# A change to a kernel

A Trainium2 kernel in raw Bass. Each change is traced through the code before it is run; then its result is given, and at the end why.

## The inputs

From the reference program:

~~~python
kernel_name = 'mk_xattn_seq_d4_seqx_r4_90f5fc'
~~~

The reference program's inputs, by name, type and shape:

~~~text
x: float32 [8, 256, 512]
ctx_2048: float32 [8, 256, 512]
mask_Bx1x2048_bf1: bool [8, 1, 512]
mask_BxS2_ik0: int32 [8, 256]
mask_Bx1xSxS2_ff0: float32 [8, 1, 256, 256]
L0_xattn_Wq: float32 [256, 256]
L0_xattn_bq: float32 [256]
L0_xattn_Wk: float32 [256, 256]
L0_xattn_bk: float32 [256]
L0_xattn_Wv: float32 [256, 256]
L0_xattn_bv: float32 [256]
L1_xattn_q_w: float32 [512, 512]
L1_xattn_q_b: float32 [512]
L1_xattn_kv_w: float32 [512, 1024]
L1_xattn_kv_b: float32 [1024]
L1_xattn_out_w: float32 [512, 512]
L1_xattn_out_b: float32 [512]
L1_xattn_postnorm_w: float32 [512]
L1_xattn_mlp_w1: float32 [512, 2048]
L1_xattn_mlp_b1: float32 [2048]
L1_xattn_mlp_w2: float32 [2048, 512]
L1_xattn_mlp_b2: float32 [512]
L2_xattn_Wq: float32 [512, 512]
L2_xattn_bq: float32 [512]
L2_xattn_Wk: float32 [512, 128]
L2_xattn_bk: float32 [128]
L2_xattn_Wv: float32 [512, 128]
L2_xattn_bv: float32 [128]
L2_xattn_Wo: float32 [512, 512]
L2_xattn_bo: float32 [512]
L2_xattn_gamma: float32 [512]
L2_xattn_beta: float32 [512]
L3_xattn_Wq: float32 [256, 256]
L3_xattn_Wk: float32 [256, 256]
L3_xattn_Wv: float32 [256, 256]
L3_xattn_Wo: float32 [256, 256]
L3_xattn_ln_q_g: float32 [256]
L3_xattn_ln_q_b: float32 [256]
L3_xattn_ln_kv_g: float32 [256]
L3_xattn_ln_kv_b: float32 [256]
L3_xattn_ffn_ln_g: float32 [256]
L3_xattn_ffn_ln_b: float32 [256]
L3_xattn_W1: float32 [256, 512]
L3_xattn_b1: float32 [512]
L3_xattn_W2: float32 [512, 256]
L3_xattn_b2: float32 [256]
~~~

## The kernel

This version passes the check below. Parts that the changes do not touch are left out, as marked.

~~~python
import numpy as np
import concourse.bass as bass
from concourse import mybir
from contextlib import ExitStack
COLS = [("bq0", 2), ("bk0", 2), ("qb1", 4), ("kb1", 4), ("pn1", 4), ("mb1", 16), ("bq2", 4), ("bk2", 1),
        ("gkv3", 2), ("bkv3", 2), ("gf3", 2), ("bf3", 2), ("b13", 4), ("b23", 2)]
ROWS = [("bv0", 256), ("vb1", 512), ("ob1", 512), ("mb2", 512), ("bv2", 128), ("bo2", 512), ("g2", 512), ("be2", 512),
        ("gq3", 256), ("bq3", 256)]
B, HALVES = 8, 2
NEG = 1e30
class Engine:
    def __init__(self, sem):
        self.ops, self.sem, self.n, self.seen = [], sem, 0, {}
    def wait(self, *tokens):
        for t in tokens:
            if t is None:
                continue
            if isinstance(t, list):
                self.wait(*t)
                continue
            sem, value = t
            if self.seen.get(id(sem), 0) < value:
                self.seen[id(sem)] = value
                self.ops.append(lambda e, s=sem, v=value: e.wait_ge(s, v))
    def do(self, f, *waits):
        self.wait(*waits)
        self.n += 1
        self.ops.append(lambda e: f(e).then_inc(self.sem, 1))
        return (self.sem, self.n)
    def quiet(self, f, *waits):
        self.wait(*waits)
        self.ops.append(f)
    def last(self):
        return (self.sem, self.n) if self.n else None
# ... lines 35 to 37 left out
class Dma(Engine):
    def __init__(self, sems, engine=None):
# ... lines 40 to 43 left out
    def go(self, out, in_, *waits):
        i = self.k % len(self.sems)
        self.k += 1
        s = self.sems[i]
        if self.count[i]:
            self.wait((s, self.count[i]))
        self.wait(*waits)
        self.count[i] += 16
        self.ops.append(lambda e: e.dma_start(out, in_).then_inc(s, 16))
        return (s, self.count[i])
# ... lines 54 to 81 left out
def build_program(nc, I, out, batches=B):
    fp32, bf16, u8, i32 = mybir.dt.float32, mybir.dt.bfloat16, mybir.dt.uint8, mybir.dt.int32
    ALU, ACT, AX = mybir.AluOpType, mybir.ActivationFunctionType, mybir.AxisListType
    ctx = ExitStack()
    with ctx:
        sem = lambda n: ctx.enter_context(nc.semaphore(n))
        pe, act, dve, pool = Engine(sem("s_pe")), Engine(sem("s_act")), Engine(sem("s_dve")), Engine(sem("s_pool"))
        sp = Dma([sem(f"s_dma{i}") for i in range(48)])
        pq = Dma([sem(f"s_pdma{i}") for i in range(16)], pool)
        aq = Dma([sem(f"s_adma{i}") for i in range(16)], act)
        PS = ctx.enter_context(nc.psum_tensor("PS", [128, 8, 512], fp32))
# ... lines 93 to 103 left out
        sb_of = lambda c, layer="": (lambda n, shape, dt=fp32: c.enter_context(nc.sbuf_tensor(layer + n, shape, dt)))
        sbg = sb_of(ctx)
# ... lines 106 to 127 left out
        for e in (act, dve):
            e.wait(t_cols)
        pe.wait(t_id, t_ones, t_idb)
# ... lines 131 to 136 left out
        def barrier(moved=None):
            tokens = [x.last() for x in (pe, act, dve, pool)] + (transfers() if moved is None else moved)
            for x in (pe, act, dve, pool, sp):
                x.wait(*tokens)
        def load_rows(sb, names):
            r = {}
            for n in names:
# ... lines 144 to 146 left out
                dve.wait(sp.go(t[:, :], I["rows"][0:1, a:a + w].broadcast_to([128, w])))
            return r
        loaded = {}
        def load_w(sb, name, k, n, chunk=None):
            t = sb("w_" + name, [128, k, n])
            loaded[name] = []
            for c in range(0, n, chunk or n):
                x = slice(c, c + (chunk or n))
                loaded[name].append(aq.go(t[:, :, x], I[name].rearrange("(k p) n -> p k n", p=128)[:, :, x]))
            return t
        def project(bank, lo, hi, pairs, *waits):
            pe.wait(bank.free, *waits)
            for i, (l, r) in enumerate(pairs[:-1]):
                pe.quiet(lambda e, l=l, r=r, i=i: e.matmul(bank.t[:, lo:hi], l, r, start=(i == 0), stop=False,
                                                           skip_group_check=True))
# ... lines 162 to 171 stand in the diff
            d1 = dve.do(lambda e: e.tensor_copy(T[1], f), d0)
            d2 = pool.do(lambda e: e.tensor_tensor(T[2], f, T[1], ALU.subtract), d1)
            F.free = [d2]
            return [t_F, d1, d2]
        def stack(dst, free, T, t_T, scr, parts, nt, d, cols_):
            view = scr.t[0:128 * 3 * nt * cols_].rearrange("(i n p q) -> i n p q", i=3, n=nt, p=128)
            w = sp.go(view.rearrange("i n p q -> p i n q"), T, t_T, scr.free)
            ready = []
            for rows, i in parts:
                ready.append(sp.go(rows, view[i].rearrange("n (h d) q -> d (n h) q", d=d), w, free))
            scr.free = ready
            return w, ready
        def stack_rows(free, T, t_T, scr, parts):
            view = scr.t[0:128 * 3 * 512].rearrange("(i d h q) -> i d h q", i=3, d=16, h=8)
            w = [sp.go(view[i].rearrange("d h q -> h d q"), T[:, i, :], t_T[i], scr.free) for i in range(3)]
            ready = []
            for rows, i, n, same in parts:
                src = view[i:i + 1].broadcast_to([n, 16, 8, 512]) if same else view[i:i + n].rearrange("i d h q -> (i d) h q")
# ... lines 190 to 192 left out
        def transposes(dsts, srcs, bank, *waits):
            pe.wait(bank.free, *waits)
# ... lines 195 to 197 left out
        def maxima_rows(M, t_M, nh, nqt, SP, MT, Q):
# ... lines 199 to 202 left out
            b_ = dve.do(lambda e: e.scalar_tensor_tensor(out=r[:, :, :], in0=m[:, :, :], scalar=-1.0, in1=m3[:, 0], op0=ALU.mult,
# ... lines 204 to 207 left out
            def turn():
                bank = bankA.next()
                pe.wait(bank.free, d_)
# ... lines 211 to 224 left out
        class Sums:
# ... lines 226 to 235 left out
            def put(self, d, at, src, t):
                x = sp.go(d.t[0][at[0]:at[1], at[2]:at[3]], src, t, d.free)
# ... lines 238 to 241 left out
            def fetch(self, d):
                d.s = self.small.next()
                d.fetched = sp.go(d.s.t[:, :], self.dense(d.t[0]), d.tokens, d.s.free)
            def invert(self, d):
                s = d.s
                b_ = dve.do(lambda e: e.reciprocal(s.t[:, :], s.t[:, :]), d.fetched)
                c_ = sp.go(self.dense(d.t[1]), s.t[:, :], b_)
                s.free = [c_]
                d.tokens = [c_]
# ... lines 251 to 269 stand in the diff
            pass
        tail = []
        def pipeline(items, a0, a1, a2, c, p, spans=((0.0, 0.9), (0.0, 0.8), (0.05, 0.8), (0.0, 1.0), (0.0, 1.0)),
                     keep=False, begin=nop):
            n = len(items)
            stages = (a0, a1, a2, c, p)
            first = 0 if a0 else 1
            for i in range(first, n + 4):
                lists = []
                for s, (f, span) in enumerate(zip(stages, spans)):
                    k = i - s
                    if f is None:
# ... lines 282 to 309 left out
        def attend(it, heads, nkt, w, scale, Pring, lhs, vones, spread=4, bankS=bankS):
            steps = []
            pend = []
            def scores(h):
                def f():
# ... lines 315 to 317 left out
                    for c0 in range(0, nkt, per):
                        bank = bankC.next()
                        pe.wait(bank.free, it.t_rows, it.st.ready, it.t_stack)
# ... lines 321 to 336 left out
            def values(g, kt):
                def f():
                    four = pend[4 * g:4 * g + 4]
                    if kt == 0:
                        it.bv = bankV if vones else bankVV.next()
                        pe.wait(it.bv.free)
                    bv = it.bv
                    pe.wait(*[P.ready for _, P in four], it.t_V)
                    if vones:
                        pe.wait(bankS.free if kt == 0 else None)
# ... lines 347 to 379 left out
        def layer0():
            with ExitStack() as lc:
# ... lines 382 to 388 left out
                T = Ring([Slot(sb(f"T{i}", [128, 3, 512], bf16)) for i in range(2)])
                F = Ring([Slot(sb(f"F{i}", [128, 512])[:, :]) for i in range(2)])
# ... lines 391 to 402 left out
                sm = sb("sm", [128, 16])
# ... lines 404 to 406 left out
                def a1(it):
# ... lines 408 to 411 left out
                    def load():
                        s.X, s.C, s.mk8, s.mk, s.mb = X.next(), C.next(), MK8.next(), MK.next(), MB.next()
                        s.tX = pq.go(s.X.t[:, :, :], I["x"][it.b].rearrange("(n p) t -> p n t", p=128), s.X.free)
                        s.tC = pq.go(s.C.t[:, :, :], I["ctx"][it.b].rearrange("(n p) t -> p n t", p=128), s.C.free)
                        t8 = pq.go(s.mk8.t[:, :], I["mask0"][it.b].broadcast_to([128, 512]), s.mk8.free)
                        s.tmk = dve.do(lambda e: e.tensor_copy(s.mk.t[:, :], s.mk8.t[:, :]), t8, s.mk.free)
                        s.tmb = dve.do(lambda e: e.tensor_scalar(s.mb.t[:, :], s.mk.t[0:1, :], -1.0, NEG, ALU.add, ALU.mult),
# ... lines 419 to 421 left out
                    def qk(w, wn, src, tsrc, bias, scr, parts):
                        hold = {}
                        def f():
                            bank, Tn, Fn = bankA.next(), T.next(), F.next()
# ... lines 426 to 433 stand in the diff
                            tk = split3([Tn.t[:, i, :] for i in range(3)], Fn, a)
                            wr, ready = stack_rows(it.st.free, Tn.t, tk, scr.next(), parts)
                            Tn.free = wr
                            it.t_stack += ready
                        return [f, (g, 0.04)]
                    def vproj(tp):
                        def f():
                            bank = bankA.next()
                            for k in range(2):
                                tt = 2 * tp + k
                                t = project(bank, 128 * k, 128 * k + 128,
                                            [(s.C.t[:, c, tt * 128:tt * 128 + 128], wv[:, c, it.h * 128:it.h * 128 + 128])
                                             for c in range(2)], s.tC, loaded["WvT0"])
# ... lines 447 to 450 left out
                            for k in range(2):
                                src = bank.t[:, 128 * k:128 * k + 128].rearrange("p (h d) -> p h d", d=16)
# ... lines 453 to 474 left out
                def a2(it):
                    QS, KS = it.st.t
                    steps = []
                    tk = []
                    def smax(h, qt):
                        def f():
                            bank = bankA.next()
                            t = pe.do(lambda e: e.matmul(bank.t[:, :], QS[0:97, h, qt * 128:qt * 128 + 128], KS[0:97, h, :],
                                                         start=True, stop=True), bank.free, it.t_stack, it.st.ready)
                            d = dve.do(lambda e: e.tensor_reduce(it.m.t[:, qt, h:h + 1], bank.t[:, :], AX.X, ALU.max), t, it.m.free)
                            bank.free = [d]
                            tk.append(d)
                            it.last_s = t
# ... lines 488 to 542 left out
                    def f1(n):
                        def f():
                            a = dve.do(lambda e: e.tensor_tensor_reduce(
                                out=Xt[:, n, :], in0=Xt[:, n, :], in1=mk[:, :], scale=1.0, scalar=0.0, op0=ALU.mult,
                                op1=ALU.add, accum_out=sm[:, n:n + 1]), s.tX, s.tmk, dve.last(), act.last(), pool.last(), s.xread)
                            b_ = act.do(lambda e: e.activation(o[:, n, :], Xt[:, n, :], ACT.Square,
                                                               accum_out=sm[:, 2 + n:3 + n]), a, OUT.free, act.last())
                            s.d = [b_] if n == 0 else s.d + [b_]
                            if n == 1:
                                s.n = dve.do(lambda e: e.tensor_reduce(sm[:, 4:5], mk[:, :], AX.X, ALU.add))
                        return f
                    def f2():
                        t = dve.do(lambda e: e.reciprocal(sm[:, 5:6], sm[:, 4:5]), s.n)
                        t = dve.do(lambda e: e.tensor_scalar(sm[:, 6:10], sm[:, 0:4], sm[:, 5:6], None, ALU.mult), t, s.d)
                        t1 = dve.do(lambda e: e.tensor_tensor(sm[:, 10:12], sm[:, 6:8], sm[:, 6:8], ALU.mult), t)
                        t2 = dve.do(lambda e: e.tensor_tensor(sm[:, 12:14], sm[:, 8:10], sm[:, 10:12], ALU.subtract), t1)
                        s.t3 = dve.do(lambda e: e.tensor_scalar(sm[:, 12:14], sm[:, 12:14], 0.0, 1e-5, ALU.max, ALU.add), t2)
                    def f3(n):
                        def f():
                            if n == 0:
                                s.te, s.tm, s.t4, s.rf = {}, {}, {}, []
                            m, x, y = me[:, n, :], ex[:, n, :], o[:, n, :]
                            s.tm[n] = dve.do(lambda e: e.tensor_tensor(m, m, RB.t[:, n, :], ALU.mult), s.t_me, s.t_rb)
                            t2 = pool.do(lambda e: e.tensor_tensor(x, x, RB.t[:, n, :], ALU.mult), s.t_me, s.t_rb)
                            s.rf += [s.tm[n], t2]
                            if n == 1:
                                RB.free = s.rf
                            t = dve.do(lambda e: e.tensor_tensor(y, m, m, ALU.mult), s.tm[n], s.d)
                            s.te[n] = [t, t2]
                        return f
                    def f3b(n):
                        def f():
                            x, y = ex[:, n, :], o[:, n, :]
                            t = dve.do(lambda e: e.tensor_tensor(x, x, y, ALU.subtract), s.te[n])
                            s.te[n] = dve.do(lambda e: e.tensor_scalar(x, x, 0.0, None, ALU.max), t)
                            if n == 1:
                                s.t4 = act.do(lambda e: e.activation(ex[:, :, :], ex[:, :, :], ACT.Sqrt), list(s.te.values()))
                                s.t5 = act.do(lambda e: e.activation(sm[:, 14:16], sm[:, 12:14], ACT.Sqrt), s.t3)
# ... lines 581 to 595 left out
                        def f():
                            x = Xt[:, n, :]
                            q = pool if n else dve
                            a = q.do(lambda e: e.tensor_tensor(x, x, me[:, n, :], ALU.add), s.last[n], s.tm[n])
                            s.last[n] = q.do(lambda e: e.tensor_tensor(o[:, n, :], x, mk[:, :], ALU.mult), a)
                            if n == 0:
                                last = list(s.last.values())
                                s.X.free = s.mk.free = s.me.free = last
                                OUT.free = [sp.go(x1[it.b].rearrange("(n p) t -> p n t", p=128), o[:, :, :], last)]
# ... lines 605 to 614 left out
        def layer1a():
            with ExitStack() as lc:
# ... lines 617 to 633 left out
                F = Ring([Slot(sb(f"F{i}", [128, 512])) for i in range(2)])
# ... lines 635 to 643 left out
                sm = sb("sm", [128, 4])
# ... lines 645 to 650 left out
                def a1(it):
# ... lines 652 to 656 left out
                    def load():
# ... lines 658 to 669 left out
                        def f():
                            bank = bankA.next()
                            t = transposes([bank.t[:, q * 128:q * 128 + 128] for q in range(4)],
                                           [s.L.t[:, tt, q * 128:q * 128 + 128] for q in range(4)], bank, s.tL)
                            a = act.do(lambda e: e.activation(s.H.t[:, :, 256 + tt * 128:384 + tt * 128],
                                                              bank.t[:, :].rearrange("p (a b) -> p a b", a=4), ACT.Copy),
                                       t, s.H.free)
                            bank.free = [a]
                            s.tH.append(a)
                        return f
                    def qk(w, wn, bias, dsts, T, scr, nc_, lo):
                        hold = {"tk": []}
                        def f(o):
                            og = 2 * it.h + o
                            if o == 0:
                                hold["T"] = T.next()
                                for x in (act, dve, pool):
                                    x.wait(hold["T"].free)
                            Tn = hold["T"]
                            bank, Fn = bankA.next(), F.next()
                            t = project(bank, 0, nc_, [(w[:, c, og * 128:og * 128 + 128], s.H.t[:, c, lo:lo + nc_])
# ... lines 691 to 698 stand in the diff
                            Tn, (Fn, Fv, a) = hold["T"], hold[o]
                            hold["tk"].append(split3([Tn.t[:, i, o, :] for i in range(3)], Fv, a))
                            Fn.free = Fv.free
                            if o == 1:
                                wr, ready = stack(None, it.st.free, Tn.t[:, :, :, :], hold["tk"], scr.next(),
                                                  [(d[32 * r:32 * r + 32, :, :], i) for d, order in dsts for r, i in enumerate(order)],
                                                  2, 32, nc_)
                                Tn.free = [wr]
# ... lines 707 to 709 left out
                        def f():
                            bank = bankA.next()
                            t = project(bank, 0, 256, [(s.H.t[:, c, tt * 128:tt * 128 + 128],
                                                        wv[:, c, it.h * 256:it.h * 256 + 256]) for c in range(4)], s.tH, loaded["v_w1"])
                            d = dve.do(lambda e: e.tensor_tensor(it.vv.t[:, tt, :], bank.t[:, 0:256],
                                                                 rows["vb1"][:, it.h * 256:it.h * 256 + 256], ALU.add),
                                       t, it.vv.free)
                            bank.free = [d]
                            it.t_V.append(d)
                            s.H.free = [t]
# ... lines 720 to 731 left out
                def a2(it):
                    QA, QB, KA, KB = it.st.t
                    tk = []
                    def smax(h, qt):
                        def f():
                            bank = bankA.next()
                            t = pe.do(lambda e: e.matmul(bank.t[:, :], QA[0:97, h, qt * 128:qt * 128 + 128], KA[0:97, h, :],
                                                         start=True, stop=True), bank.free, it.t_stack, it.st.ready)
                            d = dve.do(lambda e: e.tensor_reduce(it.m.t[:, qt, h:h + 1], bank.t[:, :], AX.X, ALU.max), t, it.m.free)
                            bank.free = [d]
                            tk.append(d)
# ... lines 743 to 768 left out
                def p(it):
                    s = it.s
                    def fet():
                        sums.fetch(it.sums)
                    def inv():
                        sums.invert(it.sums)
                    def spread():
# ... lines 776 to 784 left out
                    def f0():
# ... lines 786 to 788 left out
                    def f1():
                        s.sq, s.banks = [], []
                        L, j = s.L.t, s.at.t.rearrange("p (a b) q -> p a (b q)", a=2)
# ... lines 792 to 796 left out
                        for tt, (bank, t1) in enumerate(s.banks):
                            a = dve.do(lambda e, tt=tt, bank=bank: e.tensor_tensor(L[:, tt, :], bank.t[:, :], L[:, tt, :],
                                                                                 ALU.add), t1)
                            bank.free = [a]
                            b_ = dve.do(lambda e, tt=tt: e.tensor_tensor(L[:, tt, :], L[:, tt, :], rows["ob1"][:, :], ALU.add), a)
# ... lines 802 to 814 stand in the diff
                sb = sb_of(lc, "l1b_")
                rows = load_rows(sb, ["mb2"])
                w1 = load_w(sb, "mlp_w1", 4, 2048, 256)
# ... lines 818 to 823 left out
                for b in range(0, batches, 2):
# ... lines 825 to 827 left out
                    ty = sp.go(yn.t[:, 0:n4, :], y1[b:b + nb].rearrange("b (n p) t -> p (b n) t", p=128), yn.free)
# ... lines 829 to 840 left out
                    for o in range(16):
# ... lines 842 to 844 left out
                        a = act.do(lambda e, o=o, bank=bank: e.activation(H1.t[:, o, 0:w], bank.t[:, 0:w], ACT.Gelu_apprx_tanh,
                                                                          bias=col["mb1"][:, o:o + 1]), t, H1.free)
# ... lines 847 to 849 left out
                    last = []
# ... lines 851 to 865 left out
        def layer2():
            with ExitStack() as lc:
# ... lines 868 to 876 left out
                T = Ring([Slot(sb(f"T{i}", [128, 3, 2, 256], bf16)) for i in range(2)])
                F = Ring([Slot(sb(f"F{i}", [128, 256])[:, :]) for i in range(2)])
# ... lines 879 to 892 left out
                st_ = sb("st", [128, 2, 6])
                mv = sb("mv", [128, 2, 2])
                rs = sb("rs", [128, 2])
# ... lines 896 to 901 left out
                def a0(it):
                    s = it.s
                    def load():
# ... lines 905 to 915 left out
                        def f():
                            bank = bankA.next()
                            t = transposes([bank.t[:, q * 128:q * 128 + 128] for q in range(4)],
                                           [s.X.t[:, tt, q * 128:q * 128 + 128] for q in range(4)], bank, s.tX)
                            a = act.do(lambda e: e.activation(s.XT.t[:, :, tt * 128:tt * 128 + 128],
                                                              bank.t[:, :].rearrange("p (a b) -> p a b", a=4), ACT.Copy),
                                       t, s.XT.free)
                            bank.free = [a]
                            s.tXT = [a] if tt == 0 else s.tXT + [a]
                        return f
                    return [] if it.h else [load, nop, nop, nop, xt(0), xt(1), masks]
                def a1(it):
# ... lines 928 to 932 left out
                    if it.h == 0:
                        s.ks, s.vv = KSR.next(), VV.next()
                        s.t_k, s.t_V = [], []
# ... lines 936 to 943 stand in the diff
                        def f(o):
                            og = 2 * it.h + o
                            if o == 0:
                                hold["T"] = T.next()
                                for x in (act, dve, pool):
                                    x.wait(hold["T"].free)
                            t, *hold[o] = project3(wq, "Wq2", og * 128, s.XT.t, s.tXT, col["bq2"][:, og:og + 1], hold["T"], o)
                            s.XT.free = [t]
                        def g(o):
                            Tn, (Fn, a) = hold["T"], hold[o]
                            hold["tk"].append(split3([Tn.t[:, i, o, :] for i in range(3)], Fn, a))
                            if o == 1:
                                Q = it.qs.t
                                wr, ready = stack(None, it.qs.free, Tn.t[:, :, :, :], hold["tk"], scrq.next(),
                                                  [(Q[16 * r:16 * r + 16, :, :], i) for r, i in enumerate([0, 1, 2, 0, 1, 0])],
                                                  2, 16, 256)
                                Tn.free = [wr]
                                it.t_stack += ready + s.t_k
                        return [lambda: f(0), (lambda: g(0), 0.04), lambda: f(1), (lambda: g(1), 0.04)]
                    def k():
                        hold = {}
                        def f():
                            Tn = T.next()
                            for x in (act, dve, pool):
                                x.wait(Tn.free)
                            hold["x"] = (Tn, *project3(wk, "Wk2", 0, s.C.t, s.tC, col["bk2"][:, 0:1], Tn, 0)[1:])
                        def g():
                            Tn, Fn, a = hold["x"]
                            tk = split3([Tn.t[:, i, 0, :] for i in range(3)], Fn, a)
                            K = s.ks.t
                            wr, ready = stack(None, s.ks.free, Tn.t[:, :, 0:1, :], tk, scrk.next(),
                                              [(K[16 * r:16 * r + 16, :, :], i) for r, i in enumerate([0, 0, 0, 1, 1, 2])],
                                              1, 16, 256)
                            Tn.free = [wr]
                            s.t_k = ready + s.ks.ready
                        return [f, (g, 0.04)]
                    def v():
                        bank = bankA.next()
                        for tt in range(2):
                            t = project(bank, 128 * tt, 128 * tt + 128,
                                        [(s.C.t[:, c, tt * 128:tt * 128 + 128], wv[:, c, :]) for c in range(4)], s.tC,
# ... lines 985 to 997 left out
                def a2(it):
                    s, Q = it.s, it.qs.t
                    tk = []
                    def smax(hp, qt):
                        def f():
                            bank = bankA.next()
                            pe.wait(bank.free, it.t_stack, it.qs.ready)
# ... lines 1005 to 1028 left out
                def c(it):
                    s, Q = it.s, it.qs.t
                    pend, steps = [], []
                    def scores(kv, kt):
                        def f():
# ... lines 1034 to 1038 left out
                            add = []
# ... lines 1040 to 1051 left out
                            Pk.ready.append(act.do(lambda e: e.activation(Pk.t[:, kt, :, :], Pk.t[:, kt, :, :], ACT.Exp,
                                                                          scale=0.25), add))
                        return f
                    def values(g, kt):
                        def f():
                            two = pend[2 * g:2 * g + 2]
                            if kt == 0:
                                it.bv = bankVV.next()
                                pe.wait(it.bv.free)
                            pe.wait(*[x.ready for x in two], s.t_V)
# ... lines 1062 to 1100 left out
                def p(it):
                    s = it.s
                    def fet():
                        sums.fetch(it.sums)
                    def inv():
                        sums.invert(it.sums)
                    def spread():
# ... lines 1108 to 1117 left out
                    def f0():
# ... lines 1119 to 1121 left out
                    def f1(tt):
                        def f():
# ... lines 1124 to 1127 left out
                            a = dve.do(lambda e: e.tensor_tensor(y, bank.t[:, :], s.X.t[:, tt, :], ALU.add), t, Y.free)
                            bank.free = [a]
                            a = dve.do(lambda e: e.tensor_tensor(y, y, rows["bo2"][:, :], ALU.add), a)
                            a = dve.do(lambda e: e.bn_stats(st_[:, tt, :], y), a)
                            a = dve.do(lambda e: e.bn_aggr(mv[:, tt, :], st_[:, tt, :]), a)
                            s.a = [a] if tt == 0 else s.a + [a]
                            if tt == 1:
# ... lines 1135 to 1142 stand in the diff
                            a = dve.do(lambda e: e.tensor_scalar(y, y, mv[:, tt, 0:1], rs[:, tt:tt + 1], ALU.subtract, ALU.mult),
                                       s.t_rs)
                            a = dve.do(lambda e: e.tensor_tensor(y, y, rows["g2"][:, :], ALU.mult), a)
                            a = dve.do(lambda e: e.tensor_tensor(y, y, rows["be2"][:, :], ALU.add), a)
                            s.last = [a] if tt == 0 else s.last + [a]
# ... lines 1148 to 1154 stand in the diff
                sb = sb_of(lc, "l3_")
                rows = load_rows(sb, ["gq3", "bq3"])
                wq, wk, wv, wo = (load_w(sb, n, 2, 256) for n in ("Wq3", "Wk3", "Wv3", "Wo3"))
# ... lines 1158 to 1164 stand in the diff
                QT = Ring([Slot((sb(f"QT{i}", [128, 2, 512]), sb(f"KT{i}", [128, 2, 512]))) for i in range(2)])
                ST = Ring([Slot((sb(f"QS{i}", [128, 8, 512], bf16), sb(f"KS{i}", [128, 8, 512], bf16))) for i in range(3)])
                st_ = sb("st", [128, 8, 6])
                mv = sb("mv", [128, 8, 2])
                rs = sb("rs", [128, 8])
                T = Ring([Slot(sb(f"T{i}", [128, 3, 512], bf16)) for i in range(2)])
                F = Ring([Slot(sb(f"F{i}", [128, 512])[:, :]) for i in range(1)])
# ... lines 1172 to 1181 left out
                HTT = Slot(sb("HTT", [128, 2, 512]))
# ... lines 1183 to 1185 left out
                mv2 = sb("mv2", [128, 4, 2])
                rs2 = sb("rs2", [128, 4])
# ... lines 1188 to 1192 left out
                def a0(it):
                    s = it.s
                    def load():
                        s.X, s.qn, s.kn, s.qt = X.next(), QN.next(), KN.next(), QT.next()
                        s.tX = pq.go(s.X.t[:, :, :], x3[it.b].rearrange("(n p) t -> p n t", p=128), s.X.free)
# ... lines 1198 to 1207 stand in the diff
                            t = transposes([bank.t[:, (2 * k + cc) * 128:(2 * k + cc) * 128 + 128] for k in range(2) for cc in range(2)],
                                           [s.X.t[:, cc, (2 * tp + k) * 128:(2 * tp + k) * 128 + 128] for k in range(2) for cc in range(2)],
                                           bank, s.tX)
                            d = dve.do(lambda e: e.tensor_tensor(s.qn.t[:, 2 * tp:2 * tp + 2, :],
                                                                 bank.t[:, :].rearrange("p (a b) -> p a b", a=2),
                                                                 pos[:, 2 * tp:2 * tp + 2, :], ALU.add), t, s.qn.free)
                            bank.free = [d]
                            s.X.free = [t]
                            for k in range(2):
                                tt = 2 * tp + k
# ... lines 1218 to 1226 stand in the diff
                            a = dve.do(lambda e: e.tensor_scalar(q, q, mv[:, tt, 0:1], rs[:, tt:tt + 1], ALU.subtract, ALU.mult),
                                       s.t_rs)
                            a = dve.do(lambda e: e.tensor_tensor(q, q, rows["gq3"][:, :], ALU.mult), a)
                            s.tq.append(dve.do(lambda e: e.tensor_tensor(q, q, rows["bq3"][:, :], ALU.add), a))
                            s.tk.append(dve.do(lambda e: e.tensor_scalar(k, k, mv[:, 4 + tt, 0:1], rs[:, 4 + tt:5 + tt],
                                                                         ALU.subtract, ALU.mult), s.t_rs))
                        return f
                    def tr(cc):
                        def f():
# ... lines 1236 to 1239 left out
                            t = transposes([bank.t[:, tt * 128:tt * 128 + 128] for tt in range(4)],
                                           [s.qn.t[:, tt, cc * 128:cc * 128 + 128] for tt in range(4)], bank, s.tq)
# ... lines 1242 to 1245 left out
                            t = transposes([bank.t[:, tt * 128:tt * 128 + 128] for tt in range(4)],
                                           [s.kn.t[:, tt, cc * 128:cc * 128 + 128] for tt in range(4)], bank, s.tk)
                            a = act.do(lambda e, bank=bank: e.activation(KTt[:, cc, :], bank.t[:, :], ACT.Identity,
                                                                         bias=col["bkv3"][:, cc:cc + 1],
                                                                         scale=col["gkv3"][:, cc:cc + 1]), t, s.qt.free)
                            bank.free = [a]
# ... lines 1252 to 1258 stand in the diff
                    QS, KS = it.st.t
                    it.t_stack, it.t_V = [], []
                    steps = []
                    def qk(w, wn, k_, scr, parts):
                        hold = {}
                        def f():
                            src, ts = s.qt.t[k_], (s.t_kt if k_ else s.t_qt)
                            bank, Tn, Fn = bankA.next(), T.next(), F.next()
# ... lines 1267 to 1274 stand in the diff
                            tk = split3([Tn.t[:, i, :] for i in range(3)], Fn, a)
                            wr, ready = stack_rows(it.st.free, Tn.t, tk, scr.next(), parts)
                            Tn.free = wr
# ... lines 1278 to 1300 left out
                def a2(it):
                    QS, KS = it.st.t
                    tk = []
                    def smax(h, qt):
                        def f():
                            bank = bankA.next()
                            t = pe.do(lambda e: e.matmul(bank.t[:, :], QS[0:97, h, qt * 128:qt * 128 + 128], KS[0:97, h, :],
                                                         start=True, stop=True), bank.free, it.t_stack, it.st.ready)
                            d = dve.do(lambda e: e.tensor_reduce(it.m.t[:, qt, h:h + 1], bank.t[:, :], AX.X, ALU.max), t, it.m.free)
                            bank.free = [d]
                            tk.append(d)
# ... lines 1312 to 1345 left out
                def p(it):
                    s = it.s
                    def fet():
                        sums.fetch(it.sums)
                    def inv():
                        sums.invert(it.sums)
                    def spread():
# ... lines 1353 to 1360 left out
                    def f0():
                        s.t_at = [q.do(lambda e, n=n: e.tensor_tensor(s.nc.t[:, n, :], s.nc.t[:, n, :], RB.t[:, n, :], ALU.mult),
                                       s.t_nc, s.t_rb) for n, q in enumerate((dve, pool))]
                        RB.free = s.t_at
                    def f1(tt):
                        def f():
# ... lines 1367 to 1369 left out
                            q = s.qn.t[:, tt, :]
                            a = dve.do(lambda e: e.tensor_tensor(q, bank.t[:, 0:256], q, ALU.add), t)
                            bank.free = [a]
                            a = dve.do(lambda e: e.bn_stats(st2[:, tt, :], q), a)
                            a = dve.do(lambda e: e.bn_aggr(mv2[:, tt, :], st2[:, tt, :]), a)
                            s.a = [a] if tt == 0 else s.a + [a]
# ... lines 1376 to 1384 stand in the diff
                            s.t_rs2, HH.free))
                    def f3(cc):
                        def f():
# ... lines 1388 to 1392 left out
                            a = act.do(lambda e, bank=bank: e.activation(HTT.t[:, cc, :], bank.t[:, :], ACT.Identity,
                                                                         bias=col["bf3"][:, cc:cc + 1],
                                                                         scale=col["gf3"][:, cc:cc + 1]), t, HTT.free)
# ... lines 1396 to 1420 left out
                    def f5(cc):
                        def f():
# ... lines 1423 to 1425 left out
                            d = dve.do(lambda e: e.scalar_tensor_tensor(
                                out=RT.t[:, cc, :], in0=bank.t[:, :], scalar=col["b23"][:, cc:cc + 1], in1=RT.t[:, cc, :],
                                op0=ALU.add, op1=ALU.add), t, s.t_rt)
                            bank.free = [d]
                            s.last = [d] if cc == 0 else s.last + [d]
                            if cc == 1:
# ... lines 1432 to 1438 stand in the diff
        layer0()
        layer1a()
        layer1b()
# ... lines 1442 to 1445 left out
        def _(e):
            sp.run(e)
# ... lines 1448 to 1459 left out
def lay_out(i):
# ... lines 1461 to 1475 left out
    pos = np.zeros((512, 256), np.float32)
# ... lines 1477 to 1505 left out
~~~

## The check

Each version is built for the chip and then run in the instruction-level simulator with its race detector on. The run must end, and the outputs must be finite and agree with the reference within bounds. A version can fail by a data race, a semaphore race, a deadlock, NaN or inf, wrong values, a read of memory that it has not written, or a refusal by the build. The simulator fills memory that was never written with NaN and refuses most reads of bytes that still belong to an earlier tile.

## Change 1, to the kernel above

~~~diff
--- before.py
+++ after.py
@@ -162,10 +162,14 @@
             l, r = pairs[-1]
             return pe.do(lambda e: e.matmul(bank.t[:, lo:hi], l, r, start=(len(pairs) == 1), stop=True,
                                             skip_group_check=True))
-        def evacuate(src, t_src, T0, F, bias=None):
+        def evacuate(src, t_src, T0, F, bias=None, on_dve=True):
             b = 0.0 if bias is None else bias
             a0 = act.do(lambda e: e.activation(T0, src, ACT.Identity, bias=b), t_src)
-            return a0, act.do(lambda e: e.activation(F.t, src, ACT.Identity, bias=b), F.free)
+            if not on_dve:
+                return [act.do(lambda e: e.activation(F.t, src, ACT.Identity, bias=b), F.free)]
+            if bias is None:
+                return [a0, dve.do(lambda e: e.tensor_copy(F.t, src), t_src, F.free)]
+            return [a0, dve.do(lambda e: e.tensor_scalar(F.t, src, bias, None, ALU.add), t_src, F.free)]
         def split3(T, F, t_F):
             f = F.t
             d0 = dve.do(lambda e: e.tensor_tensor(f, f, T[0], ALU.subtract), t_F)
@@ -251,19 +255,26 @@
             def spread(self, d, dst, lo, hi, rep, free):
                 x = sp.go(dst, d.t[1][lo:hi, None, :].broadcast_to([hi - lo, rep, self.w]), d.tokens, free)
                 return x
-        magic = sbg("magic", [128, 3, 8])
-        def rstd_of(ms, var, eps, scale, *waits):
+        magic_ = {n: sbg("magic_" + n, [128, 3, 8]) for n in ("in", "out")}
+        def rstd_steps(magic, ms, var, eps, scale, waits, done):
             n = ms.shape[1]
             x, y, z = (magic[:, i, 0:n] for i in range(3))
-            t = dve.do(lambda e: e.tensor_scalar(x, var, scale, eps, ALU.mult, ALU.add), *waits, dve.last())
-            t = dve.do(lambda e: e.tensor_scalar(z.bitcast(i32), x.bitcast(i32), 1, None, ALU.arith_shift_right), t)
-            t = dve.do(lambda e: e.tensor_scalar(y.bitcast(i32), z.bitcast(i32), -1.0, float(0x5f3759df), ALU.mult, ALU.add), t)
-            for k in range(3):
-                t = dve.do(lambda e: e.tensor_tensor(z, y, y, ALU.mult), t)
-                t = dve.do(lambda e: e.tensor_tensor(z, z, x, ALU.mult), t)
-                t = dve.do(lambda e: e.tensor_scalar(z, z, -0.5, 1.5, ALU.mult, ALU.add), t)
-                t = dve.do(lambda e, o=ms if k == 2 else y: e.tensor_tensor(o, y, z, ALU.mult), t)
-            return t
+            hold = {}
+            def guess():
+                t = dve.do(lambda e: e.tensor_scalar(x, var, scale, eps, ALU.mult, ALU.add), waits(), dve.last())
+                t = dve.do(lambda e: e.tensor_scalar(z.bitcast(i32), x.bitcast(i32), 1, None, ALU.arith_shift_right), t)
+                hold["t"] = dve.do(lambda e: e.tensor_scalar(y.bitcast(i32), z.bitcast(i32), -1.0, float(0x5f3759df), ALU.mult,
+                                                             ALU.add), t)
+            def newton(k):
+                def f():
+                    t = dve.do(lambda e: e.tensor_tensor(z, y, y, ALU.mult), hold["t"])
+                    t = dve.do(lambda e: e.tensor_tensor(z, z, x, ALU.mult), t)
+                    t = dve.do(lambda e: e.tensor_scalar(z, z, -0.5, 1.5, ALU.mult, ALU.add), t)
+                    hold["t"] = dve.do(lambda e, o=ms if k == 2 else y: e.tensor_tensor(o, y, z, ALU.mult), t)
+                    if k == 2:
+                        done(hold["t"])
+                return f
+            return [guess, newton(0), newton(1), newton(2)]
         class Item:
             pass
         def nop():
@@ -426,8 +437,8 @@
                             t = project(bank, 0, 512, [(w[:, c, it.h * 128:it.h * 128 + 128], src()[:, c, :]) for c in range(2)],
                                         tsrc(), loaded[wn])
                             act.wait(Tn.free)
-                            a0, a1_ = evacuate(bank.t[:, :], t, Tn.t[:, 0, :], Fn, bias[:, it.h:it.h + 1])
-                            bank.free = [a1_]
+                            a1_ = evacuate(bank.t[:, :], t, Tn.t[:, 0, :], Fn, bias[:, it.h:it.h + 1])
+                            bank.free = a1_
                             hold["x"] = (Tn, Fn, a1_)
                         def g():
                             Tn, Fn, a = hold["x"]
@@ -691,8 +702,8 @@
                                                        for c in range(4)], s.tH, loaded[wn])
                             Fv = Slot(Fn.t[:, 0:nc_])
                             Fv.free = Fn.free
-                            a0, a1_ = evacuate(bank.t[:, 0:nc_], t, Tn.t[:, 0, o, :], Fv, bias[:, og:og + 1])
-                            bank.free = [a1_]
+                            a1_ = evacuate(bank.t[:, 0:nc_], t, Tn.t[:, 0, o, :], Fv, bias[:, og:og + 1])
+                            bank.free = a1_
                             s.H.free = [t]
                             hold[o] = (Fn, Fv, a1_)
                         def g(o):
@@ -802,13 +813,16 @@
                             s.sq.append(act.do(lambda e, tt=tt: e.activation(j[:, tt, :], L[:, tt, :], ACT.Square,
                                                                              accum_out=sm[:, tt:tt + 1]), b_, t, dve.last()))
                         s.at.free = [t, s.sq[-1]]
+                    rstd = rstd_steps(magic_["out"], sm[:, 2:4], sm[:, 0:2], 1e-6, 1.0 / 512, lambda: s.sq,
+                                      lambda t: setrs(t))
+                    def setrs(t):
+                        s.t_rs = t
                     def f2():
-                        L = s.L.t
-                        t = rstd_of(sm[:, 0:2], sm[:, 0:2], 1e-6, 1.0 / 512, s.sq)
-                        last = [dve.do(lambda e, tt=tt: e.tensor_scalar(L[:, tt, :], L[:, tt, :], sm[:, tt:tt + 1],
+                        L, t = s.L.t, s.t_rs
+                        last = [dve.do(lambda e, tt=tt: e.tensor_scalar(L[:, tt, :], L[:, tt, :], sm[:, 2 + tt:3 + tt],
                                                                         None, ALU.mult), t) for tt in range(2)]
                         s.L.free = [pq.go(y1[it.b].rearrange("(n p) t -> p n t", p=128), L[:, :, :], last)]
-                    return [nop, fet, nop, nop, inv, nop, nop, nop, spread, nop, nop, nop, f0, nop, nop, nop, f1, nop, nop, f2]
+                    return [nop, fet, nop, nop, inv, nop, nop, nop, spread, nop, nop, nop, f0, nop, nop, nop, f1, nop] + rstd + [f2]
                 pipeline(items_of(), None, a1, a2, c, p, begin=begin)
         def layer1b():
             with ExitStack() as lc:
@@ -936,8 +950,8 @@
                     def project3(w, wn, o, src, ts, bias, Tn, i_):
                         bank, Fn = bankA.next(), F.next()
                         t = project(bank, 0, 256, [(w[:, c, o:o + 128], src[:, c, :]) for c in range(4)], ts, loaded[wn])
-                        a0, a1_ = evacuate(bank.t[:, 0:256], t, Tn.t[:, 0, i_, :], Fn, bias)
-                        bank.free = [a1_]
+                        a1_ = evacuate(bank.t[:, 0:256], t, Tn.t[:, 0, i_, :], Fn, bias, False)
+                        bank.free = a1_
                         return t, Fn, a1_
                     def q():
                         hold = {"tk": []}
@@ -1135,8 +1149,9 @@
                                 s.at.free = [t]
                                 s.X.free = [a]
                         return f
-                    def f2():
-                        s.t_rs = rstd_of(rs[:, :], mv[:, :, 1], 1e-6, 1.0, s.a)
+                    def setrs(t):
+                        s.t_rs = t
+                    rstd = rstd_steps(magic_["out"], rs[:, :], mv[:, :, 1], 1e-6, 1.0, lambda: s.a, setrs)
                     def f3(tt):
                         def f():
                             y = Y.t[:, tt, :]
@@ -1148,7 +1163,7 @@
                             if tt == 1:
                                 Y.free = [sp.go(x3[it.b].rearrange("(n p) t -> p n t", p=128), Y.t[:, :, :], s.last)]
                         return f
-                    return [nop, nop, fet, nop, nop, inv, nop, nop, spread, nop, nop, f0, nop, nop, nop, f1(0), f1(1), nop, f2, f3(0), f3(1)]
+                    return [nop, nop, fet, nop, nop, inv, nop, nop, spread, nop, nop, f0, nop, nop, nop, f1(0), f1(1)] + rstd + [f3(0), f3(1)]
                 pipeline(items_of(), a0, a1, a2, c, p, ((0.0, 0.9), (0.0, 0.65), (0.1, 0.72), (0.0, 1.0), (0.0, 1.0)), keep=True)
         def layer3():
             with ExitStack() as lc:
@@ -1158,7 +1173,8 @@
                 w1 = load_w(sb, "W13", 2, 512)
                 w2 = load_w(sb, "W23", 4, 256)
                 pos = sb("pos", [128, 4, 256])
-                dve.wait(sp.go(pos[:, :, :], I["pos"].rearrange("(n p) c -> p n c", p=128)))
+                t_pos = sp.go(pos[:, :, :], I["pos"].rearrange("(n p) c -> p n c", p=128))
+                dve.wait(t_pos)
                 X = Ring([Slot(sb(f"X{i}", [128, 2, 512])) for i in range(1)])
                 QN = Ring([Slot(sb(f"QN{i}", [128, 4, 256])) for i in range(3)])
                 KN = Ring([Slot(sb(f"KN{i}", [128, 4, 256])) for i in range(1)])
@@ -1198,10 +1214,14 @@
                         s.tC = pq.go(s.kn.t[:, :, :], I["ctxT"][it.b].rearrange("(n p) t -> p n t", p=128), s.kn.free)
                         s.ln = []
                     def kn():
-                        a = dve.do(lambda e: e.tensor_tensor(s.kn.t[:, :, :], s.kn.t[:, :, :], pos[:, :, :], ALU.add), s.tC)
-                        for tt in range(4):
-                            b_ = dve.do(lambda e, tt=tt: e.bn_stats(st_[:, 4 + tt, :], s.kn.t[:, tt, :]), a)
-                            s.ln.append(dve.do(lambda e, tt=tt: e.bn_aggr(mv[:, 4 + tt, :], st_[:, 4 + tt, :]), b_))
+                        s.t_kn = pool.do(lambda e: e.tensor_tensor(s.kn.t[:, :, :], s.kn.t[:, :, :], pos[:, :, :], ALU.add), s.tC,
+                                         t_pos)
+                    def kst(lo):
+                        def f():
+                            for tt in range(lo, lo + 2):
+                                b_ = dve.do(lambda e, tt=tt: e.bn_stats(st_[:, 4 + tt, :], s.kn.t[:, tt, :]), s.t_kn)
+                                s.ln.append(dve.do(lambda e, tt=tt: e.bn_aggr(mv[:, 4 + tt, :], st_[:, 4 + tt, :]), b_))
+                        return f
                     def qn(tp):
                         def f():
                             bank = bankA.next()
@@ -1218,9 +1238,10 @@
                                 b_ = dve.do(lambda e, tt=tt: e.bn_stats(st_[:, tt, :], s.qn.t[:, tt, :]), d)
                                 s.ln.append(dve.do(lambda e, tt=tt: e.bn_aggr(mv[:, tt, :], st_[:, tt, :]), b_))
                         return f
-                    def rstd():
-                        s.t_rs = rstd_of(rs[:, :], mv[:, :, 1], 1e-5, 1.0, s.ln)
+                    def setrs(t):
+                        s.t_rs = t
                         s.tq, s.tk = [], []
+                    rstd = rstd_steps(magic_["in"], rs[:, :], mv[:, :, 1], 1e-5, 1.0, lambda: s.ln, setrs)
                     def norm(tt):
                         def f():
                             q, k = s.qn.t[:, tt, :], s.kn.t[:, tt, :]
@@ -1252,7 +1273,8 @@
                             s.t_kt.append(a)
                             s.kn.free = [t]
                         return f
-                    return [] if it.h else [load, nop, nop, nop, kn, qn(0), qn(1), nop, rstd, norm(0), norm(1), norm(2), norm(3), nop, tr(0), tr(1)]
+                    return [] if it.h else ([load, nop, nop, kn, nop, qn(0), qn(1), kst(0), kst(2)] + rstd
+                                             + [norm(0), norm(1), norm(2), norm(3), nop, tr(0), tr(1)])
                 def a1(it):
                     s = it.s
                     it.st, it.vv, it.m = ST.next(), VV.next(), M.next()
@@ -1267,8 +1289,8 @@
                             t = project(bank, 0, 512, [(w[:, c, it.h * 128:it.h * 128 + 128], src[:, c, :]) for c in range(2)], ts,
                                         loaded[wn])
                             act.wait(Tn.free)
-                            a0, a1_ = evacuate(bank.t[:, :], t, Tn.t[:, 0, :], Fn)
-                            bank.free = [a1_]
+                            a1_ = evacuate(bank.t[:, :], t, Tn.t[:, 0, :], Fn)
+                            bank.free = a1_
                             hold["x"] = (Tn, Fn, a1_)
                         def g():
                             Tn, Fn, a = hold["x"]
@@ -1376,9 +1398,10 @@
                             if tt == 3:
                                 s.nc.free = [t]
                         return f
-                    def f2():
-                        s.t_rs2 = rstd_of(rs2[:, :], mv2[:, :, 1], 1e-5, 1.0, s.a)
+                    def setrs2(t):
+                        s.t_rs2 = t
                         s.th = []
+                    rstd = rstd_steps(magic_["out"], rs2[:, :], mv2[:, :, 1], 1e-5, 1.0, lambda: s.a, setrs2)
                     def f2b(tt):
                         return lambda: s.th.append(dve.do(lambda e: e.tensor_scalar(
                             HH.t[:, tt, :], s.qn.t[:, tt, :], mv2[:, tt, 0:1], rs2[:, tt:tt + 1], ALU.subtract, ALU.mult),
@@ -1432,7 +1455,7 @@
                                 G.free = [t]
                                 RT.free = [sp.go(out[it.b].rearrange("(n p) t -> p n t", p=128), RT.t[:, :, :], s.last)]
                         return f
-                    return ([nop, nop, fet, nop, nop, nop, inv, nop, nop, nop, spread, nop, nop, nop, nop, nop, nop, f0, nop, nop] + [f1(i) for i in range(4)] + [nop, f2]
+                    return ([nop, nop, fet, nop, nop, nop, inv, nop, nop, nop, spread, nop, nop, nop, nop, nop, nop, f0, nop, nop] + [f1(i) for i in range(4)] + [nop] + rstd
                             + [f2b(i) for i in range(4)] + [nop, f3(0), f3(1), nop] + [f4(i) for i in range(4)]
                             + [nop, nop, nop, nop, nop, nop, f5(0), f5(1)])
                 pipeline(items_of(), a0, a1, a2, c, p, begin=begin)
~~~

### Trace

1. The hunks, in order.
- `evacuate`: gains `on_dve`; the fp32 copy into `F.t` moves from ScalarE to VectorE by default; it returns a list of tokens. Touches the bankA banks of `PS`, `T0`, `F`, `s_act`, `s_dve`.
- `rstd_of` becomes `rstd_steps`, four steps; `magic` becomes `magic_in` and `magic_out`, each [128, 3, 8] fp32.
- layer0 `qk`: default `evacuate`, `bank.free = a1_`.
- layer1a `qk`: the same, width `nc_`.
- layer1a `p`: rstd goes to `sm[:, 2:4]`; `f2` reads `sm[:, 2 + tt:3 + tt]`.
- layer2 `project3`: `evacuate(..., bias, False)`.
- layer2 `p`: `f2` is replaced by the steps, on `magic_out`.
- layer3: the `pos` token is named `t_pos`; `kn` moves to GpSimd; the statistics move to `kst(0)`, `kst(2)`; rstd steps on `magic_in`.
- layer3 `qk`: default `evacuate`, no bias.
- layer3 `p`: rstd steps on `magic_out`; step lists lengthen.

2. `evacuate` with `on_dve=True`, first call, layer0 `qk`. `project(bank, 0, 512, ...)` writes the whole bank, 512 fp32 on 128 partitions, and returns `t = (s_pe, n)`. Two readers follow:
- ScalarE: `a0 = act.do(lambda e: e.activation(T0, src, ACT.Identity, bias=b), t_src)`, after `act.wait(Tn.free)`.
- VectorE: `dve.do(lambda e: e.tensor_scalar(F.t, src, bias, None, ALU.add), t_src, F.free)`.

In both, `src` is `bank.t[:, :]`. Does anything keep them apart? The VectorE instruction waits on `t_src` and `F.free` only. `F.free` is set in `split3` to `[d2]`, a GpSimd token of the use two trips back in a ring of 2; on trips 0 and 1 `split3` has set nothing. The token `a0` is returned but not passed as a wait. On trip 0 both engines wait for `s_pe >= n` and start when the matmul completes. On a middle trip and the last, `d2` of an earlier trip implies only an earlier `a0`, never the present one. `Engine.do` adds no other wait.

Before the change both reads sat on ScalarE's queue, so only one engine read the bank at a time.

3. Is read against read a fault here? The Trainium skill, page "PSUM — Partial Sum Buffer", states that two engines on one bank and quadrant at once raise a collision error, and that a ScalarE read paired with a VectorE read counts, with wrong data for the colliding readers. Both readers here cover all four quadrants of one bank. The check lists a PSUM bank conflict under data race. The pair is unordered on every trip, and is met at the first `qk` of layer0.

4. The same pair elsewhere. layer1a: `src = bank.t[:, 0:nc_]`, both engines, same waits. layer3: `dve.do(lambda e: e.tensor_copy(F.t, src), t_src, F.free)` beside `a0`; `F` is a ring of 1, so `F.free` is the previous trip's `d2`, again no order against the present `a0`. Both repeat the fault later.

5. The tokens returned by the default path. `bank.free = [a0, dve token]`, so the next matmul into the bank waits for both readers. `split3`'s `d0` reads `f` and `T[0]` and waits on `t_F`, the same list, which `wait` flattens; the ScalarE write of `T0` and the VectorE write of `F.t` are both covered. VectorE takes one PSUM input and writes SBUF, with an fp32 [128, 1] pointer scalar; legal. The write of `F.t` waits on `d2`, which waited on `d1`, so the older readers of `f` are done.

6. `on_dve=False`, layer2. `a0` is still issued first and waits on `t_src`; the second activation follows on ScalarE with `F.free`, and its token is returned as a one-item list. `project3` returns `t, Fn, a1_`, and `g` unpacks `(Fn, a)`. The instruction stream equals the earlier one; one engine reads the bank.

7. `rstd_steps`. `guess` waits on `waits()` and `dve.last()`, then chains; each `newton(k)` starts from `hold["t"]`. `x`, `y`, `z` are written in `guess` before any read. Steps of other stages now interleave, so could two chains share a scratch? In layer3, `a0` uses `magic_in` and `p` uses `magic_out`; layers 1a and 2 use `magic_out` in `p` alone. Widths: 2, 2, 8, 4, all within 8 columns. A following item's `guess` overwrites `x` after `dve.last()`, which covers the prior chain provided one item's `p` steps finish before the next item's begin; the pipeline body, lines 282 to 309, is left out. The late `lambda: s.sq`, `s.a`, `s.ln` are evaluated in `guess`, after `f1` or `kst` have filled them. `done` fires at k = 2, and the consumers `f2`, `f3`, `norm`, `f2b` stand after it in the lists.

8. layer1a `sm` is [128, 4]; `sm[:, 2:4]` is in bounds, and tt = 0, 1 read columns 2 and 3, written by `newton(2)`. Can the next item's `Square` overwrite `sm[:, 0:2]` before `guess` reads it? It waits on `dve.last()`, taken at that item's `f1`. The next `newton(2)` write of columns 2:4 follows a chain begun with `dve.last()`, after the earlier `f2` readers. `setrs` is defined after the call but is reached through a lambda at step time. The arguments `1e-6, 1.0 / 512` keep their places.

9. layer3 `kn` on GpSimd. All operands are SBUF. It waits on `s.tC` and on `t_pos`, so the load of `pos` is ordered for the new engine. `kst` waits on `s.t_kn`: lo = 0 gives rows 4, 5 of `st_`, lo = 2 gives 6, 7, within 8. `s.ln` holds four q tokens and four k tokens before `guess`. `norm`'s in-place write of `k` waits on `s.t_rs`, downstream of `s.t_kn`. The load into `s.kn` waits on `s.kn.free = [t]`, the transpose that waited on `s.tk`. The old `kn` wait on `s.tC` for VectorE is now carried through `s.t_kn`. The overwrite of `mv[:, 4 + tt, :]` comes a batch later, behind `s.t_kn`, `s.tC`, `s.kn.free` and the earlier `s.tk`.

10. Space: one further scratch of 3 × 8 × 4 = 96 bytes a partition; too small to sum. Every new wait names a token already issued, so no cycle arises.

11. Weighing. Steps 5 to 10 close, apart from the unseen pipeline body. Steps 2 to 4 leave ScalarE and VectorE reading one PSUM bank with only the matmul's token in common. The lack of order holds on every schedule and first appears in layer0's first `qk`. The Trainium skill does not say how the race detector treats two readers; the bank rule it states makes the pair a conflict. The forecast is a failure by PSUM bank conflict in `evacuate`.

Verdict before the run: it fails with a data race (chance of passing: 14 in 100).

### Result

The version failed with a data race.

~~~text
PsumBankConflict: PSUM bank conflict (core 0): Activation READ(PS) and the earlier DVE READ(PS) both use PSUM bank 0, partitions 0-31, and nothing orders them: the earlier instruction is DVE instruction #3 and engine Activation is only synchronized with DVE instructions through #0.
Prior Instruction I-12540 : DVE TensorScalarPtr wait:S[s_pe]>=1 out=[dt.float32@l0_F0_set:[[512, 128], [1, 512]]] in=[dt.float32@PS_set:[[4096, 128], [1, 512]], dt.float32@cols_set:[[51, 128], [1, 1]]] op0=AluOpType.add reverse0=False op1=AluOpType.bypass reverse1=False apply_transpose=False is_tensor_scalar_addr=False is_scalar_tensor_tensor=False is_tensor_tensor_scan=False negate_second_output=False  update:S[s_dve]++1
Current Instruction I-6619 : ACT Activation wait:S[s_pe]>=1 out=[dt.bfloat16@l0_T0_set:[[1536, 128], [1, 512]]] in=[dt.float32@PS_set:[[4096, 128], [1, 512]], dt.float32@cols_set:[[51, 128], [1, 1]], 1, 0] func=ActivationFunctionType.Identity  update:S[s_act]++1
~~~

## Trying a fix

Steps 2 and 3 found this fault: Activation `I-6619` writes `l0_T0_set`, DVE `I-12540` writes `l0_F0_set`, and both read PSUM bank 0 behind only `S[s_pe]>=1`. The VectorE read needs `a0` as its wait; both branches of `evacuate` take it, which also covers step 4's layers.

~~~diff
--- before.py
+++ after.py
@@ -169,6 +169,6 @@
                 return [act.do(lambda e: e.activation(F.t, src, ACT.Identity, bias=b), F.free)]
             if bias is None:
-                return [a0, dve.do(lambda e: e.tensor_copy(F.t, src), t_src, F.free)]
-            return [a0, dve.do(lambda e: e.tensor_scalar(F.t, src, bias, None, ALU.add), t_src, F.free)]
+                return [a0, dve.do(lambda e: e.tensor_copy(F.t, src), a0, F.free)]
+            return [a0, dve.do(lambda e: e.tensor_scalar(F.t, src, bias, None, ALU.add), a0, F.free)]
         def split3(T, F, t_F):
             f = F.t
~~~

`a0` waited for the matmul, so its token orders the VectorE read after both the matmul and the ScalarE read. `bank.free` holds both readers for the next user. `a0` is issued before the new wait and waits only on older tokens, so no cycle arises; no bytes or tiles are added. The remaining risk is a second fault, hidden by the first, in the left-out pipeline body or in the split rstd and `kn` steps. A pass is likely. Chance of passing: 84 in 100.

The patched version passed the check.

The run confirms that waiting on `a0` in both `F.t` reads removes the reported conflict and that no hidden fault stops the check; the patched version was not run on a chip. It cures the fault and keeps the copy on VectorE. It gives up the overlap of the two reads of one bank. Making the ScalarE read wait on the VectorE token instead would also order them.

## Why change 1 failed

The deciding rule is in the Trainium skill, page "PSUM — Partial Sum Buffer": two engines must not access one bank and quadrant at once, reads against reads included. In the earlier kernel both reads of `evacuate` sat on ScalarE's queue, which kept them apart without a token.

By that page a chip would be harmed when the reads overlap: a collision error, status 1004, and mostly wrong data for the readers (not run on a chip).

The trace in hindsight. Steps 2 and 3 decided it: the two readers share no more than the matmul's token, and the bank rule counts read against read. One sentence of step 3 was false as written: the printed check names a data race but does not list a PSUM bank conflict under it; the result shows that classification. The result also settles the doubt in step 11: the detector reports two unordered readers of one PSUM bank on different engines as a conflict. The layer1a and layer3 repeats of step 4 were not reported in the failing run; the patched version orders them through the same `evacuate`. Steps 7 and 8 rested on the left-out pipeline body for the order of items, and the patched version passed with those hunks in place. Step 2 rested on the unprinted initial `F.free`, which the message's single wait bears out.

To carry over. When one of two accesses to a PSUM bank moves to another engine, check that a chain of waits orders the two, as one waiting on the other's token does, or that they use different quadrants. A shared wait on the matmul orders each after the matmul and neither after the other.
